# A change to a kernel

A Trainium2 kernel in raw Bass. Each change is traced through the code before it is run; then its result is given, and at the end why.

## The inputs

From the reference program:

~~~python
kernel_name = 'mk_hybrid_d1_jaxref_r4_68a8c7'
~~~

The reference program's inputs, by name, type and shape:

~~~text
L0_attn_a_x: float32 [8, 512, 256]
L0_attn_a_Wq: float32 [256, 256]
L0_attn_a_Wk: float32 [256, 256]
L0_attn_a_Wv: float32 [256, 256]
L0_attn_a_Wo: float32 [256, 256]
L0_attn_b_w_qkv: float32 [3072, 256]
L0_attn_b_w_out: float32 [256, 1024]
L0_attn_b_rel_bias: float32 [511, 16]
L0_ffn_Wg: float32 [256, 1]
L0_ffn_Wq: float32 [256, 256]
L0_ffn_Wk: float32 [256, 256]
L0_ffn_Wv: float32 [256, 256]
L0_ffn_Wo: float32 [256, 256]
~~~

## The kernel

This version passes the check below. Parts that the changes do not touch are left out, as marked.

~~~python
from collections import namedtuple
from contextlib import ExitStack
import concourse.bass as bass
from concourse import mybir
F32 = mybir.dt.float32
BF16 = mybir.dt.bfloat16
F32R = mybir.dt.float32r
U32 = mybir.dt.uint32
ALU = mybir.AluOpType
ACT = mybir.ActivationFunctionType
AXIS = mybir.AxisListType
P = 128
B, T, D = 8, 512, 256
NT, NC = T // P, D // P
H = 16
DH = D // H
DB = 64
CAP = T // 2
NS = CAP // P
PAIRS = H // 2
REL = 2 * 256 - 1
BAND = T + (NT - 1) * P
EPS = 1e-5
FAR = 1e30
BANKS = 8
ROWS_HELD = 6
LENT = 2
CONSTS = 10
HELD = 3
VALUES = NS * H * (DH + 1) + DH
SBUF_FROM, SBUF_TO = 16512, 229376
Step = namedtuple("Step", "kind s l n q", defaults=(0, 0))
# ... lines 33 to 36 left out
UNITS = {
# ... lines 38 to 49 left out
PARTS = {"c_va": 3, "c_vb": 3, "b_val": 4, "b_y": 2}
RAISES = {
# ... lines 52 to 80 left out
    "rtotal": {"b_nrm": 1},
    "norm": {"b_nrm": 1},
    "added": {"f_add": 1},
}
def raised(sem, step):
    if sem in ("sums", "scaled", "heads") and step.kind[0] == "c" and step.q < 2:
        return 0
    if sem == "moments" and step.kind == "b_y" and step.q == 0:
        return 0
    return RAISES[sem].get(step.kind, 0)
WORK = {
    "c_ln": [("dve", 1.14), ("dve", 1.14), ("pool", 0.7, 0), ("dve2", 0.33), ("dve2", 0.33), ("pool", 0.7, 1), ("dve2", 0.33), ("dve2", 0.33)],
    "c_xt": [("pe", 0.93), ("act", 0.477), ("act", 0.477)],
    "c_v": [("pe", 1.73), ("act", 0.48)],
    "c_hm": [("dve", 0.21), ("dve", 0.1)],
    "c_m": [("pe", 0.443), ("act", 0.5)],
    "c_y": [("pe", 1.727), ("dve", 1.82)],
    "f_ln": [("pool", 0.7), ("pool", 0.7, 0), ("dve2", 0.33, 0), ("dve2", 0.33), ("dve2", 0.33, 1), ("dve2", 0.33), ("dve2", 0.34), ("dve2", 0.34), ("dve2", 0.34), ("dve2", 0.34), ("act", 0.11)],
# ... lines 99 to 103 left out
    "f_gather": [("pe", 2.03), ("act", 0.48)],
    "f_q": [("pe", 1.727), ("dve", 0.65), ("dve", 0.65)],
    "f_rq": [("act", 1.17)],
    "f_xq": [("dve2", 1.25)],
    "f_k": [("pe", 1.727), ("dve", 0.65), ("dve", 0.65)],
    "f_hk": [("act", 0.55), ("act", 0.55), ("pool", 1.26, 0), ("pool", 1.26, 1)],
    "f_v": [("pe", 1.73), ("dve", 0.607)],
    "f_p1": [("pe", 0.46), ("dve", 0.598), ("dve", 0.598), ("dve", 0.598), ("dve", 0.598)],
    "f_hm": [("dve", 0.21), ("dve", 0.1)],
    "f_m": [("pe", 0.218), ("act", 0.3)],
    "f_p2": [("pe", 0.7), ("act", 0.477), ("act", 0.477), ("act", 0.477), ("act", 0.477)],
    "f_o": [("pe", 1.729), ("act", 0.5), ("dve", 0.62)],
    "f_y": [("pe", 1.05), ("dve", 1.95)],
    "f_idx": [("pe", 0.6), ("dve", 0.15), ("dve", 0.15)],
    "f_sc": [("pe", 1.729), ("act", 0.35), ("act", 0.35)],
    "f_add": [("pool", 1.3), ("pool", 1.3)],
    "b_ln": [("pool", 0.7), ("pool", 0.7, 0), ("dve2", 0.33, 0), ("dve2", 0.33), ("dve2", 0.33, 1), ("dve2", 0.33)],
    "b_xt": [("pe", 0.873), ("act", 0.477), ("act", 0.477)],
    "b_q": [("pe", 1.716), ("dve", 0.607)],
# ... lines 123 to 130 left out
    ("b_val", 3): [("pe", 0.858), ("dve", 0.607)],
    ("b_y", 0): [("pe", 3.453)],
    ("b_y", 1): [("pe", 3.453), ("dve", 1.82)],
    ("c_p1", 0): [("pe", 0.45), ("dve", 0.594), ("dve", 0.594), ("dve", 0.594), ("dve", 0.594)],
    ("c_p1", 1): [("pe", 0.345), ("dve", 0.5), ("dve", 0.5), ("dve", 0.5), ("dve", 0.5)],
    ("c_p1", 2): [("pe", 0.457), ("dve", 0.649), ("dve", 0.649), ("dve", 0.649), ("dve", 0.649)],
    ("c_p2", 0): [("pe", 0.69), ("act", 0.477), ("act", 0.477), ("act", 0.477), ("act", 0.477), ("pool", 0.59)],
    ("c_p2", 1): [("pe", 0.515), ("act", 0.37), ("act", 0.37), ("act", 0.37), ("act", 0.37), ("pool", 0.59)],
# ... lines 139 to 143 left out
    "c_xq": [("dve2", 1.25)],
    "c_dk": [("dve", 0.65), ("dve", 0.65)],
    "c_hk": [("act", 0.55), ("act", 0.55), ("pool", 1.26, 0), ("pool", 1.26, 1)],
    "f_va": [("pe", 0.887), ("dve", 0.33), ("dve", 0.35), ("dve2", 0.25)],
    "f_vb": [("pe", 0.887), ("dve", 0.33), ("dve", 0.35), ("dve2", 0.25), ("dve", 0.4)],
    ("c_va", 0): [("pe", 0.882)],
    ("c_va", 1): [("pe", 0.645)],
    ("c_va", 2): [("pe", 0.665), ("dve", 0.6), ("dve", 0.4), ("dve2", 0.4)],
    ("c_vb", 0): [("pe", 0.882)],
    ("c_vb", 1): [("pe", 0.645)],
    ("c_vb", 2): [("pe", 0.665), ("dve", 0.6), ("dve", 0.4), ("dve2", 0.4), ("dve", 0.7)],
}
TILES = {"c_p1": 1, "c_p2": 1, "f_p1": 1, "f_p2": 1, "b_row": 2, "b_val": 4, "c_va": 3, "c_vb": 3, "f_va": 3, "f_vb": 3}
ENTRY = {"c_m": 0.056, "f_m": 0.056, "c_xt": 0.056, "f_row": 0.056, "b_tr": 0.056, "b_xt": 0.056, "f_spread": 0.056,
# ... lines 158 to 160 left out
LEAVE = {"b_row": 0.097, "b_val": 0.1, "f_p1": 0.105, "f_p2": 0.105, "f_va": 0.1, "f_vb": 0.1, "c_va": 0.1,
         "c_vb": 0.1, "c_p1": 0.105, "c_p2": 0.105, "rest": 0.094}
TAIL = {"pe": 0.0, "act": 0.11, "dve": 0.083, "pool": 0.03}
PE_OUT, SIGNAL, HAND_OVER = 0.22, 0.06, 0.055
TABLES = 2.5
LOADED = {("c_ln", 0): 3.7, ("c_ln", 1): 10.2}
STORE_LOAD, FETCH, COLUMNS, CHOICE = 6.5, 5.0, 4.0, 1.0
SEVERAL = {"c_p1": 3, "c_p2": 3, "c_va": 3, "c_vb": 3, "b_row": 4, "b_nrm": 4, "b_tr": 4, "b_val": 4, "b_y": 2}
def wait_for(x, y):
    if x.kind == "c_ln":
        return STORE_LOAD
    if x.kind in ("c_q", "c_k") and y.kind == "f_vb":
        return TABLES
    if x.kind == "b_k" and y.kind == "b_v":
        return COLUMNS
    if x.kind == "f_spread" and y.kind == "f_rank":
        return -CHOICE
    return FETCH if x.kind == y.kind == "b_row" else 0
CYCLE = 2820
PLACE = {
# ... lines 181 to 231 left out
    ("cycle", "f_y"): [582, -41],
    ("cycle3", "f_add"): [5238],
    ("cycle3", "f_gate"): [4779],
    ("cycle3", "f_gather"): [4914],
    ("cycle3", "f_hk"): [2217],
    ("cycle3", "f_hm"): [4914, 5284],
    ("cycle3", "f_idx"): [4843],
# ... lines 239 to 360 left out
    ("last", "b_y"): [21445, 23655, 23655, 23654],
    ("last1", "f_add"): [17526],
    ("last1", "f_gate"): [23680],
    ("last1", "f_gather"): [21071],
    ("last1", "f_hk"): [21444],
    ("last1", "f_hm"): [18172, 20227],
    ("last1", "f_idx"): [23654],
# ... lines 368 to 381 left out
    ("last1", "f_xq"): [18540],
    ("last2", "f_add"): [3822],
    ("last2", "f_gate"): [20225],
    ("last2", "f_gather"): [19707],
    ("last2", "f_hk"): [20016],
    ("last2", "f_hm"): [20507, 19706],
    ("last2", "f_idx"): [20059],
# ... lines 389 to 404 left out
def causal_steps(s, side):
    l = 0
    def c(what, n=0, q=0):
        return Step("c_" + what, s, l, n, q)
    def val(g, u):
        return c("vb" if g % 2 else "va", g // 2, u)
    late = [Step("f_ln", s - HELD, 3)] if s >= HELD else []
# ... lines 412 to 432 left out
def ffn_steps(s, l):
    def f(what, n=0):
        return Step("f_" + what, s, l, n)
    def val(g):
        return f("vb" if g % 2 else "va", g // 2)
    out = [(f("ln"), [], []), (f("gate"), [f("ln")], []), (f("row"), [f("gate")], []), (f("rank"), [f("row")], []),
           (f("part"), [f("ln")], []), (f("idx" if l == 3 else "spread"), [f("rank")], []), (f("gather"), [f("rank"), f("part")], [])]
    out += [(f(w), [f("gather")], []) for w in ("q", "k", "v")]
    out += [(f("rq"), [f("q")], []), (f("xq"), [f("rq")], []), (f("hk"), [f("k")], [])]
    for g in range(4):
        out.append((f("p1", g), [f("xq"), f("hk")], []))
        out.append((f("p2", g), [f("m", g // 2)], [val(g - 2)] if g >= 2 else [f("gather")]))
        out.append((val(g), [f("p2", g), f("v")], [val(g - 1)] if g else []))
    out += [(f("hm", i), [f("p1", 2 * i), f("p1", 2 * i + 1)], []) for i in range(2)]
    out += [(f("m", i), [f("hm", i)], []) for i in range(2)]
    if l == 3:
        return out + [(f("sc"), [f("vb", 0), f("vb", 1), f("idx")], []), (f("add"), [f("sc")], [])]
    out += [(f("o"), [f("vb", 0), f("vb", 1)], []), (f("y", 0), [f("o"), f("spread")], []), (f("y", 1), [f("o")], [f("y", 0)])]
    return out
def biased_steps(s, old):
    l = 2
    def b(what, n=0, q=0):
        if n < 0:
            return Step("b_" + what, old, l, n + PAIRS, q)
        return Step("b_" + what, s, l, n, q)
    def row(what, r):
        return b(what, r // NT, r % NT)
    def past(n, *steps):
        return list(steps) if n >= 0 or old is not None else []
# ... lines 462 to 479 left out
def place_of(s, l):
    return int((s, l) in ((1, 0), (B - 1, 3)))
def whole():
    steps = []
    def add(layer, needs, follows):
        first, a, b = layer[0]
        steps.extend([(first, a + needs, b + follows)] + layer[1:])
        return [layer[-1][0]]
# ... lines 488 to 508 left out
def stage(x):
    if x.kind[0] == "b":
        return ("first", 0) if x.s == 0 else ("last", 0) if x.s == B - 1 else ("cycle", x.s)
    if x.l == 3:
        return (f"last{B - x.s}", 0) if x.s >= B - 2 else ("cycle3", x.s)
    return (f"first{x.s}", 0) if x.s < 2 else ("cycle", x.s)
def turn(x):
    row, cycle = stage(x)
    return PLACE[row, x.kind][x.n * SEVERAL.get(x.kind, 1) + x.q] + CYCLE * cycle
def of_step(table, x):
    return table.get((x.kind, x.q), table.get(x.kind, table["rest"]))
# ... lines 520 to 594 left out
        if x.kind in ("c_ln", "f_ln", "b_ln"):
            xn_held = True
        if x.kind in ("c_xt", "b_xt", "f_part"):
# ... lines 598 to 628 left out
        for sem in RAISES:
# ... lines 630 to 633 left out
    def ahead(self, step, now):
        return step in self.place and self.place[step] <= self.place[now]
    def after(self, sem, step, now):
        return self.counts[sem, step] if self.ahead(step, now) else 0
    def unit(self, step, now, name="o"):
        return self.units[step, name].no if self.ahead(step, now) else 0
    def emptied(self, step):
        name, reader, _ = UNITS[step.kind][-1]
        return reader, self.units[step, name].no
    def latest(self, now, *kinds):
        for x in reversed(self.order[:self.place[now]]):
            if x.kind in kinds:
                return x
        return None
def hybrid_kernel(nc, x_in, wqk_a, wv_a, wo_a, w_b, wo_b, band_in, wg_f, wq_f, wk_f, wv_f, wo_f,
                  cos_in, sin_in, sides_in, out):
    with ExitStack() as ctx:
        at = [SBUF_FROM]
        def sb(name, shape, dt=F32):
            size = {F32: 4, F32R: 4, BF16: 2, U32: 4}[dt]
            for n in shape[1:]:
                size *= n
            o = at[0]
            at[0] += -(-size // 32) * 32
            return nc.alloc_sbuf_tensor_at(name, shape, dt, offset=o)
        def over(base, columns, name, shape, dt=F32):
            return nc.alloc_sbuf_tensor_at(name, shape, dt, offset=base + 4 * columns)
        def sem(name):
            return ctx.enter_context(nc.semaphore(name))
# ... lines 663 to 675 left out
        before = sb("before", [P, P], BF16)
        ones = sb("ones", [P, P], BF16)
        slot_row = sb("slot_row", [P, CAP], BF16)
        slot_col = sb("slot_col", [P, NS])
        x = sb("x", [P, HELD, NT, D])
        xn = sb("xn", [P, NT, D])
        xnT = sb("xnT", [P, NC, T])
# ... lines 683 to 690 left out
        peaks_r = nc.alloc_sbuf_tensor_at("peaks_r", [P, 2, 2, 152], F32R, offset=at[0] - 4 * 608)
        def small(name, shape):
            return [sb(f"{name}{i}", shape) for i in range(2)]
        z, marks, rank = small("z", [P, NT]), small("marks", [P, NT, 2]), small("rank", [P, NT])
        gate = [some[:, :, 1] for some in marks]
        tokens, gates_sel = sb("tokens", [P, 2, NS], U32), sb("gates_sel", [P, 2, NS])
        token, gate_sel = [tokens[:, i] for i in range(2)], [gates_sel[:, i] for i in range(2)]
        rsums = small("rsums", [P, 2, 2, 16])
# ... lines 699 to 701 left out
        PT = sb("PT", [P, 2, 2, NT, T])
# ... lines 703 to 713 left out
        def causal_memory(i):
            def part(name, columns, shape, dt=F32):
                return over(side[i], columns, f"{name}{i}", shape, dt)
            return Causal(part("X", 0, [P, 2, 2, T], F32R), part("Xf", 0, [P, 2, 2, T]), part("HI", 2048, [P, 2, 2, T], F32R),
                          part("HIf", 2048, [P, 2, 2, T]), part("LO", 4096, [P, 2, 2, T], F32R), part("LOf", 4096, [P, 2, 2, T]),
                          [part("M0", 11264, [P, T], F32R), part("M1", 2048, [P, T], F32R)], part("Dq", 6144, [P, 2, 2, T]), part("PTc", 6144, [P, 10 * T]),
                          part("xnTc", 7168, [P, NC, T]), part("cos", 8192, [P, T]), part("sin", 8704, [P, T]), i, part("Vx", 11776, [P, 2, VALUES]) if i else Vx, rsums[i])
        def gated_memory(i):
            def part(name, columns, shape, dt=F32):
                return over(side[i], columns, f"{name}{i}", shape, dt)
            return Gated(part("gX", 0, [P, 2, 2, CAP], F32R), part("gHI", 1024, [P, 2, 2, CAP], F32R),
                         part("gLO", 2048, [P, 2, 2, CAP], F32R), part("gLOf", 2048, [P, 2, 2, CAP]),
                         part("gM", 7168, [P, 2, CAP], F32R), part("gDq", 7680, [P, 2, 2, CAP]),
                         part("PTf", 3072, [P, 2, 4, NS, CAP]), part("xn_hi", 0, [P, NT, D], F32R),
                         part("xn_lo", 1024, [P, NT, D], F32R), part("pick", 3072, [P, NT, CAP], F32R),
                         part("logit_junk", 4096, [P, NT, D]), part("gate_row", 5120, [P, T]),
                         nc.alloc_sbuf_tensor_at(f"above{i}", [P, NT, T], BF16, offset=side[i] + 4 * 5632),
                         nc.alloc_sbuf_tensor_at(f"tie{i}", [P, NT, P], BF16, offset=side[i] + 4 * 6656),
                         part("turnedf", 7680, [P, 4, CAP]), part("scaledf", 8704, [P, NC, CAP]), part("OTf", 9216, [P, NC, CAP]),
                         part("spread_t", 9728, [P, NS, T], F32R), part("xgT", 10752, [P, NC, CAP]),
                         part("of_hi", 10752, [P, NS, D], F32R), part("of_lo", 11264, [P, NS, D], F32R),
                         i, Vx[:, i], rsums[i], z[i], gate[i], rank[i],
                         part("of", 10752, [P, NS, D]), marks[i], token[i], gate_sel[i])
        causal = [causal_memory(i) for i in range(2)]
        gated = [gated_memory(i) for i in range(2)]
        def memory(step):
            return {"c": causal, "f": gated}[step.kind[0]][place_of(step.s, step.l)] if step.kind[0] != "b" else None
        ps = ctx.enter_context(nc.psum_tensor("ps", [P, BANKS, T], F32))
# ... lines 742 to 747 left out
        consts = sem("consts")
# ... lines 749 to 752 left out
        dve_read = sem("dve_read")
# ... lines 754 to 766 left out
        gate_done = sem("gate_done")
# ... lines 768 to 788 left out
        rtotal_done = sem("rtotal_done")
        norm_done = sem("norm_done")
        out_added = sem("out_added")
        blank = [sem(f"blank{i}") for i in range(2)]
        x_loaded = [[sem(f"x_loaded{s}{i}") for i in range(2)] for s in range(HELD)]
        x_stored = [sem(f"x_stored{s}") for s in range(HELD)]
        band_loaded = [sem(f"band_loaded{i}") for i in range(2)]
# ... lines 796 to 801 left out
        C_PT_AT = {0: 0, 1: 4 * T, 2: 7 * T}
        def c_p1_parts(u):
            o, parts = 0, []
            for t in C_P1[u]:
                w = (t + 1) * P
                parts.append((t, o, w))
                o += w
            return parts
        def c_p2_parts(u):
            o, parts = 0, []
            for t in C_P2[u]:
                w = T - t * P
                parts.append((t, o, w))
                o += w
            return parts, o
        def pt_c(m, u):
            _, w = c_p2_parts(u)
            o = C_PT_AT[u]
            return m.PTc[:, o:o + 4 * w].rearrange("p (h n) -> p h n", h=4)
        def group(g):
            return slice(32 * g, 32 * g + 32)
        def half(e):
            return slice(DB * e, DB * e + DB)
        def tile_of(t):
            return slice(t * P, (t + 1) * P)
        def head_values(values, i):
            at_ = (DH + 1) * i
            return values[:, at_:at_ + 2 * DH]
        def pair_of(m, now):
            if now.kind[0] == "c":
                return [some[:, now.n].rearrange("p e n -> p (e n)") for some in (m.Dq, m.X)]
            return [some.rearrange("p e c n -> p (e c n)") for some in (m.Dq, m.X)]
        def peak_places(tile, i, c, tiles):
            return tile[:, i, c, 0:P].rearrange("p (h t r) -> p h t r", h=4, r=8)[:, :, 0:tiles]
        def product(o, pairs):
            for i, (w, r) in enumerate(pairs):
                last = nc.tensor.matmul(o, w, r, start=(i == 0), stop=(i == len(pairs) - 1))
            return last
        def load_x(sp, s):
            for i in range(2):
                two = slice(2 * i, 2 * i + 2)
                sp.dma_start(x[:, s % HELD, two], xv[s][:, two]).then_inc(x_loaded[s % HELD][i], 16)
        def load_rope(sp, s):
            m = causal[place_of(s, 0)]
            for dst, src in ((m.cos, cos_in), (m.sin, sin_in)):
                sp.dma_start(dst[:], src).then_inc(w_rope[place_of(s, 0)], 16)
        def rope_loads(s):
            return 32 * (1 if s < 2 else s)
        def layers():
# ... lines 851 to 853 left out
            def at_least(engine, s, value):
                if value > reached.get((id(engine), s.num), 0):
                    reached[id(engine), s.num] = value
                    engine.wait_ge(s, value)
            def pair_step(kind, k, q=0):
                return Step(kind, k // PAIRS, 2, k % PAIRS, q)
            def y_step(s, l, i):
                return Step({0: "c_y", 2: "b_y"}.get(l, "f_y"), s, l, i, int(l == 2))
            def bank(step, name="o"):
                u = plan.units[step, name]
                first, last = u.banks[0], u.banks[-1]
                return ps[:, first, :] if first == last else ps[:, first:last + 1, :]
            def names(step):
                return [u[0] for u in UNITS[step.kind]]
            def last_unit(step, now):
                return plan.unit(step, now, names(step)[-1])
            def halves(m, step):
                both = (m.Xf if step.kind in ("c_q", "c_dq") else m.HIf)[:, step.n]
                return both[:, 0], both[:, 1]
            def moments_of(step, i):
                if step.kind == "c_ln":
                    return plan.after("moments", step, step) - 1 + i
                return plan.after("moments", y_step(step.s, step.l - 1, i), step)
            with nc.Block(no_gpsimd_drain=True) as block:
# ... lines 878 to 916 left out
                def _(pool):
                    g = nc.gpsimd
                    steps = [0]
                    def then(ins):
                        steps[0] += 1
                        ins.then_inc(const_step, 1)
                        pool.wait_ge(const_step, steps[0])
                    g.memset(pow_half[:], -0.5).then_inc(consts, 1)
                    then(g.memset(ident[:], 0.0))
                    g.affine_select(out=ident[:], in_=ident[:], compare_op=ALU.not_equal, fill=1.0, base=0,
                                    pattern=[[-1, P]], channel_multiplier=1).then_inc(consts, 1)
                    then(g.memset(later[:], 0.0))
                    own = later[:, (NT - 1) * P:NT * P]
                    g.affine_select(out=own, in_=own, compare_op=ALU.is_ge, fill=-FAR, base=0,
                                    pattern=[[-1, P]], channel_multiplier=1).then_inc(consts, 1)
                    then(g.memset(before[:], 1.0))
                    g.affine_select(out=before[:], in_=before[:], compare_op=ALU.is_gt, fill=0.0, base=0,
                                    pattern=[[1, P]], channel_multiplier=-1).then_inc(consts, 1)
                    g.memset(ones[:], 1.0).then_inc(consts, 1)
                    g.iota(slot_row[:], pattern=[[1, CAP]], base=0, channel_multiplier=0,
                           allow_small_or_imprecise_dtypes=True).then_inc(consts, 1)
                    for i in range(NS):
                        g.iota(slot_col[:, i:i + 1], pattern=[[1, 1]], base=P * i, channel_multiplier=1,
                               allow_small_or_imprecise_dtypes=True).then_inc(consts, 1)
                    for some in marks:
                        g.iota(some[:, :, 0], pattern=[[P, NT]], base=0, channel_multiplier=1,
                               allow_small_or_imprecise_dtypes=True).then_inc(consts, 1)
                    pool.wait_ge(consts, CONSTS)
                    for now in plan.order:
                        kind, s, l, n, q = now
# ... lines 947 to 953 left out
                        if kind == "f_part":
                            for i in range(2):
                                two = slice(2 * i, 2 * i + 2)
                                pool.wait_ge(high_done, plan.after("high", now, now) - 1 + i)
                                g.tensor_tensor(m.xn_lo[:, two], xn[:, two], m.xn_hi[:, two],
                                                ALU.subtract).then_inc(low_done, 1)
                        if kind in ("c_q", "c_k"):
                            turned, swapped = halves(m, now)
                            at_least(pool, w_rope[place_of(s, l)], rope_loads(s))
                            pool.wait_ge(dve_read, plan.unit(now, now))
                            g.tensor_tensor(swapped, swapped, m.sin[:], ALU.mult).then_inc(swirl_done, 1)
                            pool.wait_ge(swirl_done, plan.after("swirl", now, now))
                            g.tensor_tensor(turned, turned, swapped, ALU.add).then_inc(rope_done, 1)
                        if kind in ("c_hk", "f_hk"):
                            for e in range(2):
# ... lines 969 to 998 left out
                def _(act):
                    a = nc.scalar
                    for now in plan.order:
# ... lines 1002 to 1022 left out
                        if kind == "c_v":
                            a.activation(m.Vx[:, n, 0:2 * H * (DH + 1)].rearrange("p (h d) -> p h d", d=DH + 1)[:, :, 0:DH],
                                         bank(now).rearrange("p (h d) -> p h d", d=DH), ACT.Copy).then_inc(act_read, 1)
                        if kind == "c_rq":
                            at_least(act, w_sides, 16)
                            if s == 0 and n == 0:
                                a.activation(sel[:], sides[:, 4:6], ACT.Copy).then_inc(sel_done, 1)
                            act.wait_ge(pairs_q_done, plan.after("pairs_q", Step("c_dq", s, l, n), now))
                            both, parts = pair_of(m, now)
                            a.activation(parts, both, ACT.Copy, scale=sides[:, 0:1]).then_inc(signed_done, 1)
                        if kind in ("c_m", "f_m"):
                            parts = m.M[n][:] if kind == "c_m" else m.M[:, n]
                            a.activation(parts, bank(now) if kind == "c_m" else bank(now)[:, 0:CAP],
                                         ACT.Copy).then_inc(act_read, 1)
                        if kind == "f_rq":
                            act.wait_ge(dve_read, plan.unit(Step("f_q", s, l), now))
                            both, parts = pair_of(m, now)
                            a.activation(parts, both, ACT.Copy, scale=sides[:, 0:1]).then_inc(signed_done, 1)
                        if kind == "c_hk":
                            act.wait_ge(pairs_k_done, plan.after("pairs_k", Step("c_dk", s, l, n), now))
                            for e in range(2):
                                a.activation(m.HI[:, n, e], m.LOf[:, n, e], ACT.Copy).then_inc(high_k_done, 1)
                        if kind == "f_hk":
                            act.wait_ge(dve_read, plan.unit(Step("f_k", s, l), now))
                            for e in range(2):
                                a.activation(m.HI[:, e], m.LOf[:, e], ACT.Copy).then_inc(high_k_done, 1)
                        if kind == "c_p2":
                            _, w = c_p2_parts(q)
# ... lines 1051 to 1055 left out
                            for h, name in enumerate(names(now)):
                                act.wait_ge(act_full, plan.unit(now, now, name))
                                a.activation(pt_c(m, q)[:, h], bank(now, name)[:, 0:w], ACT.Exp,
                                             scale=float(DH) ** -0.5).then_inc(act_read, 1)
                        if kind == "f_sc":
                            act.wait_ge(dve_read, plan.unit(Step("f_idx", s, l), now))
                            for j in range(NS):
                                last = a.activation(m.of[:, j, :], bank(now)[:, j * D:(j + 1) * D], ACT.Copy,
                                                    scale=m.gate_sel[:, j:j + 1])
                            last.then_inc(act_read, 1)
                        if kind == "f_gather":
                            old = plan.latest(now, "f_add")
                            if old is not None:
                                at_least(act, out_added, 32 * plan.after("added", old, now))
                            a.activation(m.xgT[:].rearrange("p c n -> p (c n)"), bank(now), ACT.Copy).then_inc(act_read, 1)
                        if kind == "f_p2":
                            for h, name in enumerate(names(now)):
                                act.wait_ge(act_full, plan.unit(now, now, name))
                                a.activation(m.PTf[:, n % 2, h].rearrange("p k n -> p (k n)"), bank(now, name),
                                             ACT.Exp, scale=float(DH) ** -0.5).then_inc(act_read, 1)
                        if kind == "f_o":
                            act.wait_ge(dve_full, plan.unit(now, now))
                            a.activation(m.of_hi[:].rearrange("p s n -> p (s n)"), bank(now),
                                         ACT.Copy).then_inc(high_o_done, 1)
                        k = PAIRS * s + n
                        if kind == "b_k":
                            a.activation(KT2[:, k % 2, :], bank(now), ACT.Copy).then_inc(act_read, 1)
                        if kind == "b_v":
                            if k >= 3:
                                at_least(act, dve_full, plan.unit(pair_step("b_val", k - 3, 3), now))
                            a.activation(Vb[:, k % 3], bank(now).rearrange("p (t n) -> p t n", t=NT),
                                         ACT.Copy).then_inc(act_read, 1)
                        if kind == "b_row":
                            r = k * NT + q
# ... lines 1090 to 1104 left out
                def _(dve):
# ... lines 1106 to 1122 left out
                    def normalise(now, s, i):
                        p = s % HELD
                        dve.wait_ge(rstd_done, plan.after("rstd", now, now) - 1 + i)
                        for t in range(2 * i, 2 * i + 2):
                            last = v.tensor_scalar(xn[:, t, :], x[:, p, t, :], mv[:, p, t, 0:1], rstd[:, p, t:t + 1],
                                                   ALU.subtract, ALU.mult)
                        last.then_inc(xn_done, 1)
                    for now in plan.order:
# ... lines 1131 to 1200 left out
                            tiles = NT if kind == "c_hm" else NS
# ... lines 1202 to 1224 left out
                        if kind == "f_gate":
                            dve.wait_ge(sig_exp_done, plan.after("sig_exp", Step("f_ln", s, l), now))
                            v.tensor_scalar_add(m.z[:], m.gate, 1.0).then_inc(sig_sum_done, 1)
                            dve.wait_ge(sig_sum_done, plan.after("sig_sum", now, now))
                            v.reciprocal(m.gate, m.z[:]).then_inc(gate_done, 1)
                        if kind == "f_row":
                            at_least(dve, consts, CONSTS)
# ... lines 1232 to 1244 left out
                        if kind == "f_rank":
                            v.tensor_copy(m.rank[:], bank(now)[:, 0:NT]).then_inc(dve_read, 1)
                            dve.wait_ge(dve_read, plan.unit(now, now))
                            for t in range(NT):
# ... lines 1249 to 1252 left out
                                last = v.tensor_scalar(m.spread_t[:, j, :], bank(now), slot_col[:, j:j + 1], None,
                                                       ALU.is_equal)
                            last.then_inc(dve_read, 1)
                        if kind == "f_idx":
                            found = bank(now)[:, 0:2 * NS].rearrange("p (j k) -> p j k", k=2)
                            v.tensor_scalar(m.token, found[:, :, 0], float(T * s), None, ALU.add)
                            v.tensor_copy(m.gate_sel, found[:, :, 1]).then_inc(dve_read, 1)
                        if kind == "f_v":
                            v.tensor_copy(m.Vxf[:, 0:NS * H * (DH + 1)].rearrange("p (h d) -> p h d", d=DH + 1)[:, :, 0:DH],
                                          bank(now).rearrange("p (h d) -> p h d", d=DH)).then_inc(dve_read, 1)
# ... lines 1263 to 1272 left out
                        if kind == "b_q":
                            v.tensor_scalar(QT2[:, k % 2, :], bank(now), float(DB) ** -0.5, None,
                                            ALU.mult).then_inc(dve_read, 1)
                        if kind == "b_row":
                            if q == 0:
# ... lines 1278 to 1289 left out
                            v.tensor_scalar(peak[:, r % 8, :], peak[:, r % 8, :], -1.0, None,
                                            ALU.mult).then_inc(peak_done, 1)
                        if kind == "b_nrm":
                            dve.wait_ge(exp_done, plan.after("exp", Step("b_row", s, l, n, q), now))
# ... lines 1294 to 1315 left out
                def _(pe):
                    te = nc.tensor
                    def room(now, name="o"):
                        for reader, no in sorted(plan.units[now, name].freed.items()):
                            at_least(pe, read_by[reader], no)
                    def full(last, now, name="o"):
                        last.then_inc(full_of[plan.units[now, name].reader], 1)
                    def read(now, step):
                        assert plan.ahead(step, now)
                        reader, no = plan.emptied(step)
                        at_least(pe, read_by[reader], no)
                    def sums(o, parts, count, some=None):
                        for k in some or range(count):
                            for j in range(2):
                                w, r = parts(j, k)
                                last = te.matmul(o[:, j * D:(j + 1) * D], w, r, start=(k == 0 and j == 0),
                                                 stop=(k == count - 1 and j == 1))
                        return last
# ... lines 1334 to 1336 left out
                    for now in plan.order:
# ... lines 1338 to 1485 left out
                        if kind == "f_m":
                            pe.wait_ge(halves_m_done, plan.after("halves_m", Step("f_hm", s, l, n), now))
                            room(now)
                            for t in range(NS):
# ... lines 1490 to 1515 left out
                                                     head_values(m.Vxf, H * t + 8 * n + 2 * h + e),
                                                     m.PTf[:, e, h, t, :], start=(t == 0), stop=(t == NS - 1))
                        if kind == "f_idx":
                            at_least(pe, consts, CONSTS)
                            pe.wait_ge(pick_done, plan.after("pick", Step("f_rank", s, l), now))
                            room(now)
                            for j in range(NS):
                                last = product(o[:, 2 * j:2 * j + 2], [(m.pick[:, t, tile_of(j)].bitcast(F32), m.marks[:, t, :])
                                                                       for t in range(NT)])
                        if kind in ("f_o", "f_sc"):
                            pe.wait_ge(heads_done, max(plan.after("heads", Step("f_vb", s, l, i), now) for i in range(2)))
                            room(now)
                            last = sums(o, lambda j, g: (m.OTf[:, g, tile_of(j)], wof[:, g, :]), NC)
# ... lines 1529 to 1586 left out
def kernel(L0_attn_a_x, L0_attn_a_Wq, L0_attn_a_Wk, L0_attn_a_Wv, L0_attn_a_Wo, L0_attn_b_w_qkv, L0_attn_b_w_out,
# ... lines 1588 to 1591 left out
    def chunks(w):
        w = np.asarray(w)
        return np.ascontiguousarray(w.reshape(-1, P, w.shape[-1]).transpose(1, 0, 2))
# ... lines 1595 to 1598 left out
    cos2 = np.ascontiguousarray(np.tile(cos.T, (P // DH, 1)))
    sin2 = np.ascontiguousarray(np.tile(sin.T, (P // DH, 1)))
# ... lines 1601 to 1629 left out
    aps = [nc.dram_tensor(k, a.shape, mybir.dt.from_np(a.dtype), kind="ExternalInput").ap() for k, a in ins.items()]
    out = nc.dram_tensor("out", (B, T, D), F32, kind="ExternalOutput").ap()
# ... lines 1632 to 1635 left out
~~~

## The check

Each version is built for the chip and then run in the instruction-level simulator with its race detector on. The run must end, and the outputs must be finite and agree with the reference within bounds. A version can fail by a data race, a semaphore race, a deadlock, NaN or inf, wrong values, a read of memory that it has not written, or a refusal by the build. The simulator fills memory that was never written with NaN and refuses most reads of bytes that still belong to an earlier tile.

## Change 1, to the kernel above

~~~diff
--- before.py
+++ after.py
@@ -81,6 +81,8 @@
     "rtotal": {"b_nrm": 1},
     "norm": {"b_nrm": 1},
     "added": {"f_add": 1},
+    "gate_high": {"f_mk": 1},
+    "marks": {"f_mk": 1},
 }
 def raised(sem, step):
     if sem in ("sums", "scaled", "heads") and step.kind[0] == "c" and step.q < 2:
@@ -92,7 +94,7 @@
     "c_ln": [("dve", 1.14), ("dve", 1.14), ("pool", 0.7, 0), ("dve2", 0.33), ("dve2", 0.33), ("pool", 0.7, 1), ("dve2", 0.33), ("dve2", 0.33)],
     "c_xt": [("pe", 0.93), ("act", 0.477), ("act", 0.477)],
     "c_v": [("pe", 1.73), ("act", 0.48)],
-    "c_hm": [("dve", 0.21), ("dve", 0.1)],
+    "c_hm": [("dve2", 0.12), ("dve2", 0.1)],
     "c_m": [("pe", 0.443), ("act", 0.5)],
     "c_y": [("pe", 1.727), ("dve", 1.82)],
     "f_ln": [("pool", 0.7), ("pool", 0.7, 0), ("dve2", 0.33, 0), ("dve2", 0.33), ("dve2", 0.33, 1), ("dve2", 0.33), ("dve2", 0.34), ("dve2", 0.34), ("dve2", 0.34), ("dve2", 0.34), ("act", 0.11)],
@@ -104,19 +106,20 @@
     "f_gather": [("pe", 2.03), ("act", 0.48)],
     "f_q": [("pe", 1.727), ("dve", 0.65), ("dve", 0.65)],
     "f_rq": [("act", 1.17)],
-    "f_xq": [("dve2", 1.25)],
+    "f_xq": [("dve2", 1.5)],
     "f_k": [("pe", 1.727), ("dve", 0.65), ("dve", 0.65)],
     "f_hk": [("act", 0.55), ("act", 0.55), ("pool", 1.26, 0), ("pool", 1.26, 1)],
     "f_v": [("pe", 1.73), ("dve", 0.607)],
     "f_p1": [("pe", 0.46), ("dve", 0.598), ("dve", 0.598), ("dve", 0.598), ("dve", 0.598)],
-    "f_hm": [("dve", 0.21), ("dve", 0.1)],
+    "f_hm": [("dve2", 0.12), ("dve2", 0.1)],
     "f_m": [("pe", 0.218), ("act", 0.3)],
     "f_p2": [("pe", 0.7), ("act", 0.477), ("act", 0.477), ("act", 0.477), ("act", 0.477)],
     "f_o": [("pe", 1.729), ("act", 0.5), ("dve", 0.62)],
     "f_y": [("pe", 1.05), ("dve", 1.95)],
-    "f_idx": [("pe", 0.6), ("dve", 0.15), ("dve", 0.15)],
+    "f_mk": [("act", 0.2), ("dve", 0.12)],
+    "f_idx": [("pe", 0.9), ("dve", 0.15), ("dve", 0.15)],
     "f_sc": [("pe", 1.729), ("act", 0.35), ("act", 0.35)],
-    "f_add": [("pool", 1.3), ("pool", 1.3)],
+    "f_add": [("pool", 1.61), ("pool", 1.61)],
     "b_ln": [("pool", 0.7), ("pool", 0.7, 0), ("dve2", 0.33, 0), ("dve2", 0.33), ("dve2", 0.33, 1), ("dve2", 0.33)],
     "b_xt": [("pe", 0.873), ("act", 0.477), ("act", 0.477)],
     "b_q": [("pe", 1.716), ("dve", 0.607)],
@@ -131,8 +134,8 @@
     ("b_val", 3): [("pe", 0.858), ("dve", 0.607)],
     ("b_y", 0): [("pe", 3.453)],
     ("b_y", 1): [("pe", 3.453), ("dve", 1.82)],
-    ("c_p1", 0): [("pe", 0.45), ("dve", 0.594), ("dve", 0.594), ("dve", 0.594), ("dve", 0.594)],
-    ("c_p1", 1): [("pe", 0.345), ("dve", 0.5), ("dve", 0.5), ("dve", 0.5), ("dve", 0.5)],
+    ("c_p1", 0): [("pe", 0.45), ("dve", 0.632), ("dve", 0.632), ("dve", 0.632), ("dve", 0.632)],
+    ("c_p1", 1): [("pe", 0.345), ("dve", 0.515), ("dve", 0.515), ("dve", 0.515), ("dve", 0.515)],
     ("c_p1", 2): [("pe", 0.457), ("dve", 0.649), ("dve", 0.649), ("dve", 0.649), ("dve", 0.649)],
     ("c_p2", 0): [("pe", 0.69), ("act", 0.477), ("act", 0.477), ("act", 0.477), ("act", 0.477), ("pool", 0.59)],
     ("c_p2", 1): [("pe", 0.515), ("act", 0.37), ("act", 0.37), ("act", 0.37), ("act", 0.37), ("pool", 0.59)],
@@ -144,14 +147,14 @@
     "c_xq": [("dve2", 1.25)],
     "c_dk": [("dve", 0.65), ("dve", 0.65)],
     "c_hk": [("act", 0.55), ("act", 0.55), ("pool", 1.26, 0), ("pool", 1.26, 1)],
-    "f_va": [("pe", 0.887), ("dve", 0.33), ("dve", 0.35), ("dve2", 0.25)],
-    "f_vb": [("pe", 0.887), ("dve", 0.33), ("dve", 0.35), ("dve2", 0.25), ("dve", 0.4)],
+    "f_va": [("pe", 0.887), ("dve", 0.48), ("dve", 0.24), ("dve2", 0.25)],
+    "f_vb": [("pe", 0.887), ("dve", 0.48), ("dve", 0.24), ("dve2", 0.25), ("dve", 0.38)],
     ("c_va", 0): [("pe", 0.882)],
     ("c_va", 1): [("pe", 0.645)],
-    ("c_va", 2): [("pe", 0.665), ("dve", 0.6), ("dve", 0.4), ("dve2", 0.4)],
+    ("c_va", 2): [("pe", 0.665), ("dve", 0.75), ("dve", 0.29), ("dve2", 0.46)],
     ("c_vb", 0): [("pe", 0.882)],
     ("c_vb", 1): [("pe", 0.645)],
-    ("c_vb", 2): [("pe", 0.665), ("dve", 0.6), ("dve", 0.4), ("dve2", 0.4), ("dve", 0.7)],
+    ("c_vb", 2): [("pe", 0.665), ("dve", 0.75), ("dve", 0.29), ("dve2", 0.46), ("dve", 0.64)],
 }
 TILES = {"c_p1": 1, "c_p2": 1, "f_p1": 1, "f_p2": 1, "b_row": 2, "b_val": 4, "c_va": 3, "c_vb": 3, "f_va": 3, "f_vb": 3}
 ENTRY = {"c_m": 0.056, "f_m": 0.056, "c_xt": 0.056, "f_row": 0.056, "b_tr": 0.056, "b_xt": 0.056, "f_spread": 0.056,
@@ -232,6 +235,7 @@
     ("cycle", "f_y"): [582, -41],
     ("cycle3", "f_add"): [5238],
     ("cycle3", "f_gate"): [4779],
+    ("cycle3", "f_mk"): [4779],
     ("cycle3", "f_gather"): [4914],
     ("cycle3", "f_hk"): [2217],
     ("cycle3", "f_hm"): [4914, 5284],
@@ -361,6 +365,7 @@
     ("last", "b_y"): [21445, 23655, 23655, 23654],
     ("last1", "f_add"): [17526],
     ("last1", "f_gate"): [23680],
+    ("last1", "f_mk"): [23680],
     ("last1", "f_gather"): [21071],
     ("last1", "f_hk"): [21444],
     ("last1", "f_hm"): [18172, 20227],
@@ -382,6 +387,7 @@
     ("last1", "f_xq"): [18540],
     ("last2", "f_add"): [3822],
     ("last2", "f_gate"): [20225],
+    ("last2", "f_mk"): [20225],
     ("last2", "f_gather"): [19707],
     ("last2", "f_hk"): [20016],
     ("last2", "f_hm"): [20507, 19706],
@@ -436,16 +442,17 @@
     def val(g):
         return f("vb" if g % 2 else "va", g // 2)
     out = [(f("ln"), [], []), (f("gate"), [f("ln")], []), (f("row"), [f("gate")], []), (f("rank"), [f("row")], []),
-           (f("part"), [f("ln")], []), (f("idx" if l == 3 else "spread"), [f("rank")], []), (f("gather"), [f("rank"), f("part")], [])]
+           (f("part"), [f("ln")], []), (f("idx"), [f("rank"), f("mk")], []) if l == 3 else (f("spread"), [f("rank")], []), (f("gather"), [f("rank"), f("part")], [])]
     out += [(f(w), [f("gather")], []) for w in ("q", "k", "v")]
     out += [(f("rq"), [f("q")], []), (f("xq"), [f("rq")], []), (f("hk"), [f("k")], [])]
     for g in range(4):
         out.append((f("p1", g), [f("xq"), f("hk")], []))
-        out.append((f("p2", g), [f("m", g // 2)], [val(g - 2)] if g >= 2 else [f("gather")]))
+        out.append((f("p2", g), [f("m", g // 2)], [val(g - 2)] if g >= 2 else [f("gather")] + [f("idx")] * (l == 3)))
         out.append((val(g), [f("p2", g), f("v")], [val(g - 1)] if g else []))
     out += [(f("hm", i), [f("p1", 2 * i), f("p1", 2 * i + 1)], []) for i in range(2)]
     out += [(f("m", i), [f("hm", i)], []) for i in range(2)]
     if l == 3:
+        out.append((f("mk"), [f("gate")], [Step("f_idx", s - 1, l)] if s else []))
         return out + [(f("sc"), [f("vb", 0), f("vb", 1), f("idx")], []), (f("add"), [f("sc")], [])]
     out += [(f("o"), [f("vb", 0), f("vb", 1)], []), (f("y", 0), [f("o"), f("spread")], []), (f("y", 1), [f("o")], [f("y", 0)])]
     return out
@@ -676,7 +683,7 @@
         before = sb("before", [P, P], BF16)
         ones = sb("ones", [P, P], BF16)
         slot_row = sb("slot_row", [P, CAP], BF16)
-        slot_col = sb("slot_col", [P, NS])
+        slot_col = sb("slot_col", [P, NT])
         x = sb("x", [P, HELD, NT, D])
         xn = sb("xn", [P, NT, D])
         xnT = sb("xnT", [P, NC, T])
@@ -691,8 +698,9 @@
         peaks_r = nc.alloc_sbuf_tensor_at("peaks_r", [P, 2, 2, 152], F32R, offset=at[0] - 4 * 608)
         def small(name, shape):
             return [sb(f"{name}{i}", shape) for i in range(2)]
-        z, marks, rank = small("z", [P, NT]), small("marks", [P, NT, 2]), small("rank", [P, NT])
-        gate = [some[:, :, 1] for some in marks]
+        smalls = sb("smalls", [P, 3, 2, NT])
+        z, gate, rank = [[smalls[:, k, i] for i in range(2)] for k in range(3)]
+        marks = sb("marks", [P, NT, 4], F32R)
         tokens, gates_sel = sb("tokens", [P, 2, NS], U32), sb("gates_sel", [P, 2, NS])
         token, gate_sel = [tokens[:, i] for i in range(2)], [gates_sel[:, i] for i in range(2)]
         rsums = small("rsums", [P, 2, 2, 16])
@@ -733,7 +741,7 @@
                          part("spread_t", 9728, [P, NS, T], F32R), part("xgT", 10752, [P, NC, CAP]),
                          part("of_hi", 10752, [P, NS, D], F32R), part("of_lo", 11264, [P, NS, D], F32R),
                          i, Vx[:, i], rsums[i], z[i], gate[i], rank[i],
-                         part("of", 10752, [P, NS, D]), marks[i], token[i], gate_sel[i])
+                         part("of", 10752, [P, NS, D]), marks, token[i], gate_sel[i])
         causal = [causal_memory(i) for i in range(2)]
         gated = [gated_memory(i) for i in range(2)]
         def memory(step):
@@ -789,6 +797,8 @@
         rtotal_done = sem("rtotal_done")
         norm_done = sem("norm_done")
         out_added = sem("out_added")
+        gate_high_done = sem("gate_high_done")
+        marks_done = sem("marks_done")
         blank = [sem(f"blank{i}") for i in range(2)]
         x_loaded = [[sem(f"x_loaded{s}{i}") for i in range(2)] for s in range(HELD)]
         x_stored = [sem(f"x_stored{s}") for s in range(HELD)]
@@ -935,11 +945,8 @@
                     g.memset(ones[:], 1.0).then_inc(consts, 1)
                     g.iota(slot_row[:], pattern=[[1, CAP]], base=0, channel_multiplier=0,
                            allow_small_or_imprecise_dtypes=True).then_inc(consts, 1)
-                    for i in range(NS):
+                    for i in range(NT):
                         g.iota(slot_col[:, i:i + 1], pattern=[[1, 1]], base=P * i, channel_multiplier=1,
-                               allow_small_or_imprecise_dtypes=True).then_inc(consts, 1)
-                    for some in marks:
-                        g.iota(some[:, :, 0], pattern=[[P, NT]], base=0, channel_multiplier=1,
                                allow_small_or_imprecise_dtypes=True).then_inc(consts, 1)
                     pool.wait_ge(consts, CONSTS)
                     for now in plan.order:
@@ -1057,6 +1064,14 @@
                                 act.wait_ge(act_full, plan.unit(now, now, name))
                                 a.activation(pt_c(m, q)[:, h], bank(now, name)[:, 0:w], ACT.Exp,
                                              scale=float(DH) ** -0.5).then_inc(act_read, 1)
+                        if kind == "f_mk":
+                            at_least(act, consts, CONSTS)
+                            act.wait_ge(gate_done, plan.after("gate", Step("f_gate", s, l), now))
+                            old = plan.latest(now, "f_idx")
+                            if old is not None:
+                                at_least(act, dve_read, plan.unit(old, now))
+                            a.activation(m.marks[:, :, 0], slot_col[:], ACT.Copy)
+                            a.activation(m.marks[:, :, 1], m.gate, ACT.Copy).then_inc(gate_high_done, 1)
                         if kind == "f_sc":
                             act.wait_ge(dve_read, plan.unit(Step("f_idx", s, l), now))
                             for j in range(NS):
@@ -1253,10 +1268,15 @@
                                 last = v.tensor_scalar(m.spread_t[:, j, :], bank(now), slot_col[:, j:j + 1], None,
                                                        ALU.is_equal)
                             last.then_inc(dve_read, 1)
+                        if kind == "f_mk":
+                            dve.wait_ge(gate_high_done, plan.after("gate_high", now, now))
+                            v.tensor_tensor(m.marks[:, :, 2], m.gate, m.marks[:, :, 1], ALU.subtract)
+                            v.tensor_scalar(m.marks[:, :, 3], m.gate, 0.0, None, ALU.mult).then_inc(marks_done, 1)
                         if kind == "f_idx":
-                            found = bank(now)[:, 0:2 * NS].rearrange("p (j k) -> p j k", k=2)
-                            v.tensor_scalar(m.token, found[:, :, 0], float(T * s), None, ALU.add)
-                            v.tensor_copy(m.gate_sel, found[:, :, 1]).then_inc(dve_read, 1)
+                            found = bank(now)[:, 0:4 * NS].rearrange("p (j k) -> p k j", k=4)
+                            v.tensor_scalar(m.token, found[:, 0], float(T * s), None, ALU.add)
+                            v.tensor_reduce(m.gate_sel, bank(now)[:, 0:4 * NS].rearrange("p (j k) -> p j k", k=4)[:, :, 1:4],
+                                            AXIS.X, ALU.add).then_inc(dve_read, 1)
                         if kind == "f_v":
                             v.tensor_copy(m.Vxf[:, 0:NS * H * (DH + 1)].rearrange("p (h d) -> p h d", d=DH + 1)[:, :, 0:DH],
                                           bank(now).rearrange("p (h d) -> p h d", d=DH)).then_inc(dve_read, 1)
@@ -1516,11 +1536,11 @@
                                                      head_values(m.Vxf, H * t + 8 * n + 2 * h + e),
                                                      m.PTf[:, e, h, t, :], start=(t == 0), stop=(t == NS - 1))
                         if kind == "f_idx":
-                            at_least(pe, consts, CONSTS)
+                            pe.wait_ge(marks_done, plan.after("marks", Step("f_mk", s, l), now))
                             pe.wait_ge(pick_done, plan.after("pick", Step("f_rank", s, l), now))
                             room(now)
                             for j in range(NS):
-                                last = product(o[:, 2 * j:2 * j + 2], [(m.pick[:, t, tile_of(j)].bitcast(F32), m.marks[:, t, :])
+                                last = product(o[:, 4 * j:4 * j + 4], [(m.pick[:, t, tile_of(j)], m.marks[:, t, :])
                                                                        for t in range(NT)])
                         if kind in ("f_o", "f_sc"):
                             pe.wait_ge(heads_done, max(plan.after("heads", Step("f_vb", s, l, i), now) for i in range(2)))
~~~

### Trace

1. The hunks, in order.
- `RAISES`: adds `gate_high` and `marks`, each raised once by `f_mk`.
- `WORK`: timing figures, plus an `f_mk` row of ACT then DVE.
- `PLACE`: `f_mk` in rows `cycle3`, `last1`, `last2`.
- `ffn_steps`: `f_idx` needs `f_mk`. The first two `f_p2` follow `f_idx` when l == 3. `f_mk` needs `f_gate` and follows the previous sequence's `f_idx`.
- Buffers: `slot_col` [P,4]. z, gate and rank are packed in `smalls`. One F32R `marks` [P,4,4] serves both memories.
- Two new semaphores.
- Pool: four `slot_col` iotas, no marks iotas.
- ACT and DVE: new `f_mk` blocks. DVE `f_idx` reads groups of four columns.
- PE `f_idx`: waits on `marks_done`, not `consts`, and multiplies F32R by F32R into columns 4j..4j+3.

2. Does `CONSTS = 10` still match? Before: pow_half, ident, later, before, ones and slot_row give 6, slot_col 2, marks 2, total 10. After: 6 + 4 + 0 = 10. `pool.wait_ge(consts, CONSTS)` is still met exactly.

3. Is column 0 right? The old iota gave `marks[p,t,0] = 128t + p`. The new `slot_col[:, i]` has base P*i and channel multiplier 1: the same for i = 0..3. ACT copies [P,4] into the stride-4 column 0 of [P,4,4]. Older users index `slot_col[:, j:j+1]` with j < 2, unchanged. Values reach 511, nine bits. The Trainium skill does not give F32R's mantissa width. The kernel's high/low splits need a modest width, and nine bits is a small demand, so this is only a slight risk.

4. Who writes all 16 marks columns before PE reads? ACT writes columns 0 and 1, DVE columns 2 and 3. PE waits `marks_done` at the count for that `f_mk`. DVE raises it on its second instruction, after `dve.wait_ge(gate_high_done, ...)`. ACT raises that on its second copy. The Trainium skill describes the ScalarE and VectorE queues as strict FIFO, and the increment rides on the last engine instruction, so the earlier sibling write is covered. Column 3 is gate times 0.0, and a sigmoid value is finite, so it is 0. No NaN enters.

5. Is there a same-engine read after write without a wait? The skill page on VectorE perf modes warns that the automatic DRAIN after each op does not make one safe. DVE's reciprocal writes `m.gate` and raises `gate_done`. `f_mk` on DVE reads gate after `gate_high_done`, raised by ACT only after it waited `gate_done`. That chain closes it. Inside DVE `f_mk`, the subtract writes column 2 and the multiply writes column 3 from gate, so neither reads the other's result. The subtract's two SBUF inputs both start at partition 0: same quadrant. On ACT, `slot_col` comes from Pool, covered by `at_least(act, consts, CONSTS)`.

6. `marks` is now shared. Can `f_mk(s+1)` overwrite it while PE still reads for `f_idx(s)`? First trip, s = 0: `latest` finds no `f_idx`, and nothing has read marks. Middle, s = 3: the `follows` entry puts `f_idx(2)` ahead, `old` is that step, and ACT waits `dve_read` at its unit. DVE raises it after reading the bank the matmuls filled, so PE has finished. DVE's own writes come after `gate_high_done`, which follows that wait. Last, s = 7, uses memory 1 but the same marks, and the rule names `f_idx(6)` regardless of memory. Closed for all trips.

7. Could these waits form a cycle? `f_mk(s)` needs `f_gate(s)` and `f_idx(s-1)`; `f_idx(s)` needs `f_mk(s)` and `f_rank(s)`; `f_p2` follows `f_idx`. Every edge points forward. All engines walk one `plan.order`, and each wait names the same or an earlier step. In `last1` the place 23680 of mk is later than idx at 23654, but the dependency is explicit. `in_order` is partly left out, so its handling is not visible.

8. Does every table have `f_mk`? `stage` for l == 3 returns only `cycle3`, `last2` or `last1`, and all three have one-element lists; the index is 0*1 + 0. `WORK` has it, and `of_step` falls back to `rest`. `UNITS` is partly left out. `f_mk` uses no bank, and no printed line calls `names` or `unit` on it; other steps without a bank exist, such as `f_gate`.

9. `pick` sits at columns 3072..4095 and `PTf` at 3072..7167. Can `f_p2`'s exponentials overwrite pick before the now later `f_idx` reads it? The new `[f("idx")] * (l == 3)` places idx before both early `f_p2`. ACT waits `act_full` from the `f_p2` matmuls, issued on PE after idx; the skill says matmuls complete in program order. Closed by that edge. `f_p2` at n = 2 and 3 follows earlier values.

10. May a later `f_ln` rewrite `gate[0]` while `f_mk` still reads it? The write-side waits are left out. The next layer in the same memory reuses the side area holding PTf, hence comes after `f_p2`, and so after `f_idx` and `f_mk`. `gate[1]` is a separate slice of `smalls`. No printed line shows a conflict.

11. PE legality and PSUM. pick is F32R, so dropping `.bitcast(F32)` gives two F32R operands. Stationary is [128,128], moving [128,4] contiguous, output 4 fp32 columns. marks is written by instructions with an F32R output, as `xn_lo` is. j = 0 writes columns 0..3, j = 1 columns 4..7. The second group's start clears bits, not data, and the first group has finished. Bank size is ample. The dropped `consts` wait loses nothing for marks, since `marks_done` carries it through ACT.

12. DVE decode: `"p (j k) -> p k j"` with k = 4 gives [P,4,2], and `found[:, 0]` is [P,2], columns 0 and 4: token positions, plus T*s. The reduction takes [P,2,3], columns 1..3 of each j, over X into [P,2]: high + low + 0 restores gate. It has an fp32 output and a single PSUM input. The order `AXIS.X, ALU.add` cannot be compared with a printed call; a small risk remains.

13. Buffers as views: `m.z[:]`, `m.rank[:]` and `m.gate` are [P,4] views of `smalls`. Bytes: z, marks and rank used 6 × 32 = 192; now 96 + 64 = 160. `slot_col` still pads to 32. Space shrinks. The two semaphores are few beside the 256 on the core, of which some are reserved.

14. Weighing: the riskiest access is the rewrite of the single `marks`. It is closed by `at_least(act, dve_read, plan.unit(old, now))` together with the `follows` edge. The pick/PTf overlap is closed by the new `f_p2` edge. Unseen planner lines and the reduction's argument order leave some doubt. No fault follows from the printed lines, so the forecast is a pass.

Verdict before the run: it passes the check (chance of passing: 80 in 100).

### Result

The version passed the check.

## Why change 1 passed

A near version read memory that it had not written, or went out of bounds:

~~~text
RuntimeError: Attempt to read data for sbuf tensor pick1_152 (id: 109) accessed memory that's potentially conflicting with
  - PTf1_149 (line 667, 
~~~

From that version to this one:

~~~diff
--- before.py
+++ after.py
@@ -448,5 +448,5 @@
     for g in range(4):
         out.append((f("p1", g), [f("xq"), f("hk")], []))
-        out.append((f("p2", g), [f("m", g // 2)], [val(g - 2)] if g >= 2 else [f("gather")]))
+        out.append((f("p2", g), [f("m", g // 2)], [val(g - 2)] if g >= 2 else [f("gather")] + [f("idx")] * (l == 3)))
         out.append((val(g), [f("p2", g), f("v")], [val(g - 1)] if g else []))
     out += [(f("hm", i), [f("p1", 2 * i), f("p1", 2 * i + 1)], []) for i in range(2)]
~~~

The easiest place to break is `pick`, which shares storage with `PTf`. In the code, `part("pick", 3072, [P, NT, CAP], F32R)` covers columns 3072 to 4095, and `part("PTf", 3072, [P, 2, 4, NS, CAP])` covers 3072 to 7167. At layer 3 `f_idx` reads `pick` on PE. `f_gather`, whose matmul lines are left out, very likely reads it too, since it needs `f_rank`.

The near version's first two `f_p2` steps followed only `f("gather")`. The plan could therefore put `f_idx` after an `f_p2` whose ACT exponentials write `PTf`. Its message names the pair: a read of `pick1` against `PTf1`. Memory 1 at layer 3 is the last sequence, since `place_of` returns 1 only for (1, 0) and (B - 1, 3).

This version adds `[f("idx")] * (l == 3)`. PE then issues the idx matmuls first, and ACT waits on `act_full` for the later `f_p2` matmuls. The TensorE skill page says matmuls complete in program order.

The kernel before the change had no such edge. Its order came from `PLACE` and planner lines that are left out; the new need of `f_idx` on `f_mk` likely disturbed it.

The deciding rule, from the code and the message: every reader of an aliased buffer must precede the step that overwrites it. The near version's effect on a chip was not run; the code suggests wrong `token` and `gate_sel` values.

The trace in hindsight. The forecast was right. Step 9 decided it: it found the overlap of `pick` and `PTf` and the edge that closes it, as the near version's message confirms. Step 7's "place 23680 of mk is later than idx at 23654" quotes the printed places correctly, but how a place becomes an order lies in planner lines that are left out, so its effect on the order stays open. Step 10 rested on left-out write-side waits, and step 8 partly on the left-out `UNITS`. Recounted and holding: 10 constants, and 192 bytes falling to 160. Step 14 ranked the shared `marks` above the overlap, though the only near failure shown is the overlap. The pass settles the argument order of the reduction, the missing `UNITS` lines and F32R precision for this check; it does not settle F32R precision on a chip.

To carry over. When a change adds a dependency that can delay one reader of an aliased buffer in a planned order, list all readers of that buffer and check that an explicit edge puts each before the step that overwrites it.
